# A change to a kernel

A Trainium2 kernel in raw Bass. Each change is traced through the code before it is run; then its result is given, and at the end why.

## The inputs

From the reference program:

~~~python
kernel_name = 'mk_xattn_seq_d1_seqx_r2_432b35'
~~~

The reference program's inputs, by name, type and shape:

~~~text
x: float32 [16, 256, 512]
ctx_1024: float32 [16, 256, 512]
fside_BxSx2_0: float32 [16, 256, 2]
fside_BxS2x2_0: float32 [16, 256, 2]
mask_BxS2_bf1: bool [16, 256]
L0_xattn_q_norm_g: float32 [512]
L0_xattn_q_norm_b: float32 [512]
L0_xattn_kv_norm_g: float32 [512]
L0_xattn_kv_norm_b: float32 [512]
L0_xattn_in_proj_w: float32 [1536, 512]
L0_xattn_in_proj_b: float32 [1536]
L0_xattn_out_proj_w: float32 [512, 512]
L0_xattn_out_proj_b: float32 [512]
L0_xattn_spatial_scale: float32 [16]
L0_xattn_spatial_offset: float32 [16]
L0_xattn_mlp_norm_g: float32 [512]
L0_xattn_mlp_norm_b: float32 [512]
L0_xattn_mlp_w1: float32 [2048, 512]
L0_xattn_mlp_b1: float32 [2048]
L0_xattn_mlp_w2: float32 [512, 2048]
L0_xattn_mlp_b2: float32 [512]
~~~

## The kernel

This version passes the check below. Parts that the changes do not touch are left out, as marked.

~~~python
import itertools
import math
from contextlib import ExitStack
import concourse.bass as bass
from concourse import mybir
F32 = mybir.dt.float32
F16 = mybir.dt.float16
BF16 = mybir.dt.bfloat16
U8 = mybir.dt.uint8
ALU = mybir.AluOpType
ACT = mybir.ActivationFunctionType
AX = mybir.AxisListType
# ... lines 13 to 16 left out
PASSES = ((HI, HI), (HI, LO), (LO, HI))
# ... lines 18 to 24 left out
        self.engine, self.reached = engine, {}
    def wait_ge(self, sem, value):
        if value > self.reached.get(id(sem), 0):
            self.reached[id(sem)] = value
            self.engine.wait_ge(sem, value)
def due(slot, first, every, count):
    k, rest = divmod(slot - first, every)
    return (k,) if rest == 0 and 0 <= k < count else ()
def build_block(nc, x, ctx, tok_xy, q_xy, mask, w_qkv, w_o, w_1, w_2, cols, b_o, b_2, sp_scale, sp_offset, out, w2_dram):
    B, L, D = x.shape
    T = ctx.shape[1]
    H = sp_scale.shape[1]
# ... lines 37 to 40 left out
    HG, HPG = H // 4, 4
    MT = FF // P
    N_ITEMS = B * H
    N_HG = B * HG
    N_TILES = B * LC
    SCORE_SCALE = float(HD) ** -0.5
    assert (B, L, T, D, HD, KT, HG, MT) == (16, 256, 256, 512, 32, 4, 4, 16)
    es = ExitStack()
    with es:
        ARENA, ARENA_END = 16512, 229344
        at, top = {}, [ARENA]
# ... lines 52 to 65 left out
        q_neg = sb("q_neg", [P, B * LC * 2], F32)
# ... lines 67 to 133 left out
        c_stage = [[sb(f"c_stage{i}_{half_of}", [P, 2, D], F32, off) for half_of, off in enumerate(halves)] for i, halves in enumerate((
            (at["p_nat"], at["p_nat"] + HALF_STAGE), (at["hid"], at["x1"] + HALF_STAGE), (at["hid"] + HALF_STAGE, at["u"] + HALF_STAGE),
            (at["x1"], at["w_2"]), (at["hT"], at["u"])))]
        w_2_made = [sb(f"w_2_made{i}", [P, 2, D], F16, off) for i, off in enumerate((
            at["hT"] + HALF_STAGE, at["hT"] + HALF_STAGE + D * 4, at["x1"] + KT * D * 4))]
        mask_f32 = sb("mask_f32", [B, T], F32, at["attnT"] + HG * L * 2 + 4 * T)
# ... lines 140 to 144 left out
        mask_u8 = sb("mask_u8", [B, T], U8, at["attnT"] + HG * L * 2)
        cols_sq = sb("cols_sq", [P, cols.shape[1]], F32, at["attnT"] + HG * L * 2 + T)
        mask_row = sb("mask_row", [B, T], F16, at["attnT"] + HG * L * 2 + 2 * T)
# ... lines 148 to 159 left out
        DMA = 16
        G_Q, B_Q, G_KV, B_KV, B_IN, G_M, B_M, B_1 = 0, 4, 8, 12, 16, 28, 32, 36
        SEC_Q, SEC_K, SEC_V, SEC_O = range(4)
        ITEM, GROUP, BATCH = 1, HPG, H
# ... lines 164 to 182 left out
        N_STEPS = B * MT
        LAST_CHUNK = B * N_CHUNKS - 1
# ... lines 185 to 189 left out
        s_xhi, s_xlo, s_xt = sem("s_xhi"), sem("s_xlo"), sems("s_xt", 4)
# ... lines 191 to 233 left out
        def run_groups(run):
            first = 2 * run % HG
            return slice(first, first + 2)
# ... lines 237 to 240 left out
        def n_tile(b, n):
            return 4 * b + n + 1
# ... lines 243 to 250 left out
        def qk_at(slot, first):
            yield from (G for G in due(slot, first, GROUP, N_HG) if G != 1)
            if slot == first + GROUP + 1:
                yield 1
# ... lines 255 to 257 left out
        V_PROJ, O_PROJ, H_APPLY = (0, 4), (22, 23), (24, 25)
        def of_batch(slot, steady):
            for tt in range(LC):
                for b in range(B):
                    if slot == steady[tt] + BATCH * b + (b == B - 1):
                        yield b, tt
        def v_at(slot, tt, by):
            return [b for b in range(B) if slot == V_PROJ[tt] + by + BATCH * b + ((3, 1)[tt] if b == 0 else 0)]
        def behind(slots, by):
            return tuple(at + by for at in slots)
# ... lines 268 to 270 left out
        for slot in range(FIRST_SLOT, LAST_SLOT):
            for tt in range(2):
                vo_uses += [("v", b, tt) for b in due(slot, V_PROJ[tt], BATCH, B)]
            vo_uses += [("o", b, tt) for b, tt in of_batch(slot, O_PROJ)]
# ... lines 275 to 277 left out
        vo_before = dict(zip(in_vo[1:], in_vo))
        def vo_empty(use):
            if use not in vo_before:
                return s_qklo, n_qk(0, 1)
            kind, b, n = vo_before[use]
            if kind == "o":
                return s_x1, n_half(b, n)
            return v_ready(b, n)
        x_rows = x.rearrange("b (c p) d -> (b c) p d", p=P)
        c_rows = ctx.rearrange("b (c p) d -> (b c) p d", p=P)
        out_rows = out.rearrange("b (c p) d -> (b c) p d", p=P)
        ps_bias = {SEC_K: ps_down[0], SEC_Q: ps_down[1], SEC_V: ps_pv}
        ROWS = 32 * (KT - 1) + 1
        ps_bias_1, ps_tot = ps_up[1], ps_up[0]
        MIX = {0: 0, 1: 1, 2: 0, 4: 2, 5: 2, 6: 2, 7: 2}
        BIASED = (0, 1, 2, 4, 5, 6, 7)
        spread_of = ps_up[1][:, 0:3 * P]
        def gram_of(w):
            return ps_tot[:, P:2 * P]
        def of_tensor(w):
            return slice(13 + w, 14 + w)
        fill = attnT[:, HI, 0:2, :]
        mask_kept = stack[97:97 + B, 0, 0, 0, :]
        def row_of(sec):
            return row_q if sec == SEC_Q else row_kv
        def bias_rows(bank):
            return bank[0:ROWS, 0:P]
        def bias_turned(bank, c):
            return bank[:, c * P:c * P + ROWS]
        def bias_columns(bank, c):
            return bank[:, c * P:(c + 1) * P].rearrange("p (q r) -> p q r", q=KT)[:, :, 0]
        def pair(which):
            return slice(2 * which, 2 * which + 2)
        def at_tile(slot, steady, *early):
            for b, slots in enumerate(early):
                yield from ((b, n) for n in range(4) if slot == slots[n])
            for n in range(4):
                for b in due(slot, steady[n] + BATCH * len(early), BATCH, B - len(early)):
                    yield b + len(early), n
        def at_pair(slot, steady, *early):
            for b, slots in enumerate(early):
                yield from ((b, which) for which in range(2) if slot == slots[which])
            for which in range(2):
                for b in due(slot, steady[which] + BATCH * len(early), BATCH, B - len(early)):
                    yield b + len(early), which
        def after_first(slot, steady, second):
            if slot == second:
                yield 1
            for b in due(slot, steady + BATCH, BATCH, B - 2):
                yield b + 2
        def x_parts(b, n):
            return (x_first if b == 0 and n >= 2 else x_nat)[:, n % 2, :, :]
        def xT_of(b, which):
            return xT[:, (2 * b + which) % XT_RING, :, :, :]
        def query_side(G):
            return 1 - G % 2
        def qk_of(G, which):
            place = 1 if which else 2 * (G % 2)
            his = slice(1, 3) if which else slice(0, 2)
            bank = ps_vo[:, 0:L] if (G, which) == (0, 1) else ps_qk[:, which * L:(which + 1) * L]
            return bank, qk_parts[:, his, place, :], qk_parts[:, 0 if which else 2, place, :]
        def qk_bias(G, which):
            sec = SEC_Q if which else SEC_K
            return bias_qkv[:, sec * KT + G % HG:sec * KT + G % HG + 1]
        def w_src(sec):
            src = w_o if sec == SEC_O else w_qkv[:, sec * D:(sec + 1) * D]
            return src.rearrange("(k p) n -> p k n", p=P)
        def c_half(n, half_of):
            if n < N_CHUNKS:
                rows = w_1[2 * half_of * P:(2 * half_of + 2) * P, n * D:(n + 1) * D]
            else:
                m = KT * (n - N_CHUNKS) + 2 * half_of
                rows = w_2[m * P:(m + 2) * P, :]
            return rows.rearrange("(k p) n -> p k n", p=P)
        STAGE_OF = (0, 1, 2, 3, 4, 2, 1, 0)
        def staged(n, k):
            return c_stage[STAGE_OF[n]][k // 2][:, k % 2, :]
        def whole_of(w, k):
            sec = {AT[s]: s for s in range(4)}.get(w)
            return staged(w - AT_W1, k) if sec is None else w_stage[sec][:, k, :]
        def upper_halves(w, k):
            return whole_of(w, k).bitcast(BF16).rearrange("p (n two) -> p n two", two=2)[:, :, 1]
        def n_staged(n):
            return DMA * (n // C_STAGES + 1)
        def w2_stage(s):
            return w_2_sb[:, s % W2_RING, :, :].bitcast(F32).rearrange("p w n -> p (w n)")
        def w2_made(s):
            return w_2_made[s % W2_RING][:].bitcast(F32).rearrange("p w n -> p (w n)")
        def n_made(s):
            return DMA * (s // W2_RING + 1)
        def steps_at(slot, first, every, count):
            for k in range(count):
                if slot == first + every * k + (every * k >= N_STEPS - MT):
                    yield k
# ... lines 372 to 374 left out
        def sync_program(engine):
            e, gate = engine, Gate(engine)
            def load_tile(b, n):
                gate.wait_ge(s_xlo, n_tile(b - 1, n))
# ... lines 379 to 408 left out
            def x_turn(b, n):
                gate.wait_ge(s_xlo, n_tile(b, n))
                if n < 2:
                    gate.wait_ge(s_qk, n_qk(4 * (b - 2) + 3, 1))
                else:
                    gate.wait_ge(s_qk, n_qk(4 * (b - 1) + 3, 0))
                    gate.wait_ge(s_v, n_half(b - 1, 1))
                e.dma_start_transpose(xT_of(b, n // 2)[:, n % 2, :, :], x_parts(b, n).rearrange("p w d -> p (w d)")).then_inc(s_xt[n], DMA)
# ... lines 417 to 444 left out
            def load_w2_last():
                gate.wait_ge(s_qk, 2 * N_HG)
                gate.wait_ge(s_v, 2 * B)
# ... lines 448 to 464 left out
                if n >= C_STAGES:
                    gate.wait_ge(s_wlo, n_piece(stage, 2 * half_of + 1))
                    gate.wait_ge(s_brow, 3 + stage + 1)
                e.dma_start(c_stage[stage][half_of][:], c_half(n, half_of)).then_inc(s_wc[stage][half_of], DMA)
            def store_w2(s):
                gate.wait_ge(s_wlo, n_piece(N_CHUNKS, s))
                e.dma_start(w2_dram[s], w2_made(s)).then_inc(s_w2st[s % W2_RING], DMA)
            def load_small():
                e.dma_start(scale_neg[:], sp_scale.to_broadcast([P, H])).then_inc(s_small, DMA)
                e.dma_start(offset_sb[:], sp_offset.to_broadcast([P, H])).then_inc(s_small, DMA)
                e.dma_start(q_neg[:], q_xy).then_inc(s_small, DMA)
            def load_mask():
                e.dma_start(mask_u8[:], mask).then_inc(s_mask, DMA)
            def load_out_bias():
                e.dma_start(b_o_sb[:], b_o.to_broadcast([P, D])).then_inc(s_bo, DMA)
            def load_mlp_bias():
                e.dma_start(b_2_sb[:], b_2.to_broadcast([P, D])).then_inc(s_b2, DMA)
            for slot in range(FIRST_SLOT, LAST_SLOT + 1):
                if slot == -32:
                    e.dma_start(cols_sb[:], cols).then_inc(s_cols, DMA)
                for sec, at_slot in ((SEC_K, -31), (SEC_Q, -29)):
                    if slot == at_slot:
                        load_quarters(sec)
                for sec, at_slot in ((SEC_V, -18), (SEC_O, -14)):
                    if slot == at_slot:
                        load_weight(sec)
                if slot == -28:
                    load_small()
                    load_coordinates(0)
                    load_mask()
                if slot == 0:
                    load_out_bias()
                if slot == 6:
                    load_mlp_bias()
                if slot == -17:
                    keep_mask()
                if slot == -16:
                    for ring in range(STACK_RING):
                        mask_copy(ring)
                for G in qk_at(slot, QK_PROJ + 4):
                    stack_copies(G)
                for i in due(slot, 4 + FIRST, ITEM, SPLIT):
                    p_turn(FIRST + i)
                for b, n in at_tile(slot, (-18, -17, -9, -8), (-27, -26, -20, -19), (5, 6, 8, 9), (14, 15, 23, 24)):
                    x_turn(b, n)
                for b, tt in of_batch(slot, behind(H_APPLY, 2)):
                    h_turn(b, tt)
                for s in due(slot, 22, ITEM, MT):
                    store_w2(s)
                for s in due(slot, DOWN - 2, ITEM, LAST_STEP):
                    load_w2(s)
                if slot == DOWN - 2 + LAST_STEP - MT:
                    load_w2_last()
                for b, n in at_tile(slot, (-33, -32, -21, -20), (-32, -32, -32, -32), (-2, -1, 2, 3), (6, 7, 11, 12)):
                    load_tile(b, n)
                for b in after_first(slot, -3, 1):
                    load_coordinates(b)
                for tt in range(LC):
                    for b in due(slot, 18 + tt, BATCH, B):
                        load_residual(2 * b + tt)
                    for b in due(slot, DOWN + MT + 2 + tt, BATCH, B):
                        if 2 * b + tt < N_TILES - 1:
                            store_out(2 * b + tt)
                        else:
                            store_last()
                for n in range(2 * N_CHUNKS):
                    for half_of in range(2):
                        if slot == CHUNK_AT[n][half_of]:
                            load_chunk(n, half_of)
            for ring in range(X1_RING):
                last = (N_TILES - 1 - ring) // X1_RING
                e.wait_ge(s_store[ring], DMA * (last + (2 if ring == (N_TILES - 1) % X1_RING else 1)))
        def tensor_program(engine):
            e, gate = engine, Gate(engine)
            def weight_bias(sec, pieces=range(KT)):
                gate.wait_ge(s_cols, DMA)
                b_ln = B_Q if sec == SEC_Q else B_KV
                if sec == SEC_V:
                    gate.wait_ge(s_row, ROW_Q)
                for k in pieces:
                    if sec == SEC_V:
                        gate.wait_ge(s_w[0], DMA)
                    else:
                        gate.wait_ge((s_wk if sec == SEC_K else s_wq)[k], DMA)
                    for q in range(KT):
                        mm = e.matmul(ps_bias[sec][32 * q:32 * q + 1, 0:P], cols_sb[:, b_ln + k:b_ln + k + 1], w_stage[sec][:, k, q * P:(q + 1) * P],
                                      start=(k == 0), stop=(k == KT - 1))
                if k == KT - 1:
                    mm.then_inc(s_brow)
            def turn_bias(sec):
                gate.wait_ge(s_row, AT[sec] + 1)
                gate.wait_ge(s_id, ID_EYE)
                e.transpose(bias_turned(ps_bias[sec], 1), row_of(sec)[0:ROWS, :], ident[0:ROWS, 0:ROWS]).then_inc(s_bturn)
            def turn_bias_1():
                gate.wait_ge(s_row, ROW_1)
                for c in range(N_CHUNKS):
                    mm = e.transpose(bias_turned(ps_bias_1, c), rows_1[0:ROWS, c * P:(c + 1) * P], ident[0:ROWS, 0:ROWS])
                mm.then_inc(s_bturn)
            def w1_bias(c, k):
                gate.wait_ge(s_wc[STAGE_OF[c]][k // 2], n_staged(c))
                for q in range(KT):
# ... lines 566 to 610 left out
            def qk_project():
                for G in range(N_HG):
                    b, hg = divmod(G, HG)
                    for which, sec in ((0, SEC_K), (1, SEC_Q)):
                        for tt in range(LC):
                            gate.wait_ge(s_xt[2 * which + tt], DMA * (b + 1))
# ... lines 617 to 620 left out
                        for k in range(KT):
                            if G == 0:
                                gate.wait_ge(s_wpart[sec], k + 1)
                            for wp, xp in PASSES:
                                last = (k, wp, xp) == (KT - 1,) + PASSES[-1]
                                mm = e.matmul(qk_of(G, which)[0], w_sec[sec][:, wp, k, hg * P:(hg + 1) * P],
                                              xT_of(b, which)[:, :, xp * KT + k, :], start=(k, wp, xp) == (0, 0, 0), stop=last)
                                if last:
                                    mm.then_inc(s_qk)
                                yield
            def vo_project():
                for use in vo_uses:
                    kind, b, tt = use
                    if kind == "v":
                        gate.wait_ge(s_xt[tt], DMA * (b + 1))
# ... lines 636 to 641 left out
                    for k in range(KT):
                        for xp, wp in PASSES:
                            first, last = (k, xp, wp) == (0, 0, 0), (k, xp, wp) == (KT - 1,) + PASSES[-1]
                            if kind == "v":
                                mm = e.matmul(bank[:], xT_of(b, 0)[:, tt, xp * KT + k, :],
                                              w_sec[SEC_V][:, wp, k, :], start=first, stop=last)
                            else:
                                mm = e.matmul(bank[:], attnT[:, xp, k, tt * P:(tt + 1) * P],
                                              w_sec[SEC_O][:, wp, k, :], start=first, stop=last)
                            if last:
                                mm.then_inc(s_v if kind == "v" else s_o)
                            yield
# ... lines 654 to 691 left out
            def attend(run):
# ... lines 693 to 699 left out
                for g in range(2):
                    for n, (tc, pp, vp) in enumerate(rounds):
# ... lines 702 to 720 left out
            def mlp_down(s):
# ... lines 722 to 727 left out
                for tt in range(LC):
                    if m == 0:
                        gate.wait_ge(s_out, 2 * (b - 1) + tt + 1)
                    for hp, wp in PASSES:
                        left, first, last = hid[:, chunk % HID_RING, i, hp, tt * P:(tt + 1) * P], (m, hp, wp) == (0,) + PASSES[0], (m, hp, wp) == (MT - 1,) + PASSES[-1]
                        if 2 * b + tt == N_TILES - 1:
                            for part in range(2):
                                mm = e.matmul(last_banks[part][:, 0:HALF], left, w_2_sb[:, s % W2_RING, wp, part * HALF:(part + 1) * HALF], start=first, stop=last)
                        else:
                            mm = e.matmul(ps_down[tt][:], left, w_2_sb[:, s % W2_RING, wp, :], start=first, stop=last)
# ... lines 738 to 762 left out
            for slot in range(FIRST_SLOT, LAST_SLOT + 1):
# ... lines 764 to 766 left out
                for at_slot, count in ((-30, 1), (-29, 3), (-28, 1)):
                    if slot == at_slot:
# ... lines 769 to 773 left out
                for sec, pieces, at_slot in ((SEC_K, range(2), -30), (SEC_K, range(2, KT), -29), (SEC_Q, range(KT), -27), (SEC_V, range(KT), 0)):
                    if slot == at_slot:
# ... lines 776 to 806 left out
                vo_ready += STEPS * len(list(of_batch(slot, O_PROJ)))
                if list(of_batch(slot, O_PROJ)):
                    o_left = 2 * STEPS if list(of_batch(slot, O_PROJ))[0][1] == 0 else o_left
# ... lines 810 to 833 left out
        def scalar_program(engine):
# ... lines 835 to 858 left out
            def w2_hi(s):
                c, m = divmod(s, CH)
                gate.wait_ge(s_gs, GS[AT_W2 + c])
                gate.wait_ge(s_w2st[s % W2_RING], n_made(s) - DMA)
                gate.wait_ge(s_bturn, ROW_1)
                e.activation(w_2_made[s % W2_RING][:, HI, :], staged(N_CHUNKS + c, m), ACT.Copy, scale=w_2_scale[:, c:c + 1]).then_inc(s_whi)
            def v_hi(b, tt):
                gate.wait_ge(s_v, n_half(b, tt))
                if b < 2:
                    e.activation(v_whole[:, b, tt, :], ps_vo[:], ACT.Copy).then_inc(s_vhi)
                    return
                gate.wait_ge(s_pv, attended(H * (b - 1) - 1))
                e.activation(v_parts[:, b % 2, tt, HI, :], ps_vo[:], ACT.Copy).then_inc(s_vhi)
            def qk_hi(G, which):
                gate.wait_ge(s_qk, n_qk(G, which))
                read_by = G - 1 if which else G - 2
                if read_by == 0:
                    gate.wait_ge(s_head0, 2 * DMA)
                if read_by >= 0:
                    gate.wait_ge(s_stack[read_by % STACK_RING], n_stack(read_by))
                gate.wait_ge(s_bcol, BIAS_Q if which else BIAS_K)
                src, hi, _ = qk_of(G, which)
                twice = src.rearrange("p (o l) -> p o l", o=1).to_broadcast([P, 2, L])
                e.activation(hi, twice, ACT.Identity, bias=qk_bias(G, which)).then_inc(s_qkhi)
            def exps(i):
                ring = i % SOFT_RING
                gate.wait_ge(s_inv, min((i - SOFT_RING) // 2 + 1, FIRST // 2))
                gate.wait_ge(s_one, n_summed((i - SOFT_RING) // 2))
                for lc in range(LC):
                    gate.wait_ge(s_max, 2 * i + lc + 1)
                    e.activation(soft[:, ring, lc, :], soft[:, ring, lc, :], ACT.Exp, scale=-1.0, bias=neg_max[:, ring, lc:lc + 1],
                                 accum_out=row_sum[:, ring, lc:lc + 1]).then_inc(s_exp)
            def scaled_sums(k):
                pair_of = slice(2 * k % SOFT_RING, 2 * k % SOFT_RING + 2)
                gate.wait_ge(s_exp, 4 * k + 4)
                gate.wait_ge(s_inv, k - SOFT_RING // 2 + 1)
                e.activation(row_one[:, pair_of, :], row_sum[:, pair_of, :], ACT.Copy, scale=1.0 / P_SCALE).then_inc(s_one)
            def whole(i):
                gate.wait_ge(s_turn, i + 1)
                gate.wait_ge(s_pv, attended(i - PT_RING))
                e.activation(pT_whole[:, i % PT_RING, :, :].rearrange("p c l -> p (c l)"), ps_down[i % 2][:], ACT.Copy).then_inc(s_whole)
            def attn_hi(run):
                gate.wait_ge(s_pv, attended(RUN * run + RUN - 1))
                gate.wait_ge(s_o, n_half(2 * run // HG - 1, 1))
                e.activation(attnT[:, HI, run_groups(run), :], run_bank(), ACT.Copy, scale=p_unit(run)).then_inc(s_ahi)
            def first_x_hi(n):
                gate.wait_ge(s_ap, n + 1)
                e.activation(x_parts(0, n)[:, HI, :], raw[:, n, :], ACT.Copy).then_inc(s_xhi0)
            def weight_hi_first(sec):
                gate.wait_ge(s_gs, GAINED_Q if sec == SEC_Q else GS[AT[sec]])
                for k in range(KT):
                    e.activation(w_sec[sec][:, HI, k, 0:P], w_stage[sec][:, k, 0:P], ACT.Copy, scale=gain[:, sec, k:k + 1]).then_inc(s_fhi)
            def dist_square(b, c):
                gate.wait_ge(s_xy, DMA * (b + 1))
                gate.wait_ge(s_cst, 1)
                gate.wait_ge(s_bias, H * (b - DIST_RING + 1))
                gate.wait_ge(s_d2, b)
                gate.wait_ge(s_hlo, 2 * (b - 2))
                for lc in range(LC):
                    dst = (dist[:, b % DIST_RING, lc, :], sq[:, lc, :])[c]
                    col = (b * LC + lc) * 2 + c
                    e.activation(dst, tok_rows[:, c, :], ACT.Square, bias=q_neg[:, col:col + 1]).then_inc(s_sq)
            def dist_sqrt(b):
                gate.wait_ge(s_d2, b + 1)
                d = dist[:, b % DIST_RING, :, :]
                e.activation(d, d, ACT.Sqrt).then_inc(s_dist)
            def up_out(s):
                chunk, i = divmod(s, CH)
                gate.wait_ge(s_m1, s + 1)
                gate.wait_ge(s_hidlo, chunk - U_RING + 1)
                gate.wait_ge(s_gs, GS[AT_W1 + 3])
                gate.wait_ge(s_bcol, BIAS_1)
                gate.wait_ge(s_wlo, n_piece(5, KT - 1))
                e.activation(u[:, chunk % U_RING, i, :], ps_up[s % 2][:, 0:L], ACT.Identity, scale=up_scale[:, chunk % N_CHUNKS:chunk % N_CHUNKS + 1],
                             bias=bias_1[:, s % MT:s % MT + 1]).then_inc(s_u)
            def mlp_gelu(chunk):
                gate.wait_ge(s_u, CH * (chunk + 1))
                tile = u[:, chunk % U_RING, :, :]
                e.activation(tile, tile, ACT.Gelu).then_inc(s_gelu)
            def mlp_gelu_last(part):
                gate.wait_ge(s_u, CH * LAST_CHUNK + (part + 1) * CH // 2)
                tile = u[:, LAST_CHUNK % U_RING, half_chunk(part), :]
                e.activation(tile, tile, ACT.Gelu).then_inc(s_gelu)
            for slot in range(FIRST_SLOT, LAST_SLOT + 1):
                if slot == -32:
                    columns_square()
                for n in range(4):
                    if slot == -30 + n:
                        first_x_hi(n)
                for k in due(slot, 2 + FIRST, 2, SPLIT // 2):
                    scaled_sums(FIRST // 2 + k)
                for which in range(2):
                    for G in qk_at(slot, QK_PROJ + 2 * which + 1):
                        if not 0 <= slot < UP:
                            qk_hi(G, which)
                for run in due(slot, ATTEND + 1, RUN, N_RUNS):
                    if slot >= UP:
                        attn_hi(run)
                for i in due(slot, 4, ITEM, FIRST):
                    whole(i)
                for i in due(slot, 0, ITEM, N_ITEMS):
                    exps(i)
                for which in range(2):
                    for G in qk_at(slot, QK_PROJ + 2 * which + 1):
                        if 0 <= slot < UP:
                            qk_hi(G, which)
                for run in due(slot, ATTEND + 1, RUN, N_RUNS):
                    if slot < UP:
                        attn_hi(run)
                for s in steps_at(slot, UP, 1, N_STEPS):
                    up_out(s)
                for tt in range(TC):
                    for b in v_at(slot, tt, 2):
                        v_hi(b, tt)
                for sec, at_slot in ((SEC_K, -26), (SEC_Q, -19), (SEC_V, 1)):
                    if slot == at_slot:
                        bias_row(sec)
                if slot == 17:
                    bias_rows_1()
                for sec, at_slot in ((SEC_K, -26), (SEC_Q, -20)):
                    if slot == at_slot:
                        weight_hi_first(sec)
                for half_of in due(slot, 0, ITEM, 2):
                    weight_hi(SEC_V, range(2 * half_of, 2 * half_of + 2))
                for half_of in due(slot, 2, ITEM, 2):
                    weight_hi(SEC_O, range(2 * half_of, 2 * half_of + 2))
                if slot == -4:
                    dist_sqrt(0)
                for c in range(2):
                    if slot == -25:
                        dist_square(0, c)
                    for b in after_first(slot, -1 + c, 7 + c):
                        dist_square(b, c)
                for step in due(slot, 4, ITEM, MT):
                    w1_hi(*divmod(step, KT))
                for s in due(slot, 20, ITEM, MT):
                    w2_hi(s)
                for chunk in steps_at(slot, UP + CH - 1, CH, LAST_CHUNK):
                    mlp_gelu(chunk)
                for part in due(slot, UP + CH * LAST_CHUNK + 2, CH // 2, 2):
                    mlp_gelu_last(part)
                for b in after_first(slot, 2, 10):
                    dist_sqrt(b)
        def vector_program(engine):
            e, gate = engine, Gate(engine)
            def column_sums():
                gate.wait_ge(s_colsq, 1)
                e.tensor_reduce(sums[:, 0:13], cols_sq[:].rearrange("p (s k) -> p s k", k=KT), AX.X, ALU.add).then_inc(s_colsum)
            def mix_columns():
                gate.wait_ge(s_tot, 1)
                for n, (g, shift) in enumerate(((2, 3), (0, 1), (7, 8))):
                    e.scalar_tensor_tensor(out=mix[:, n:n + 1], in0=ps_tot[:, shift:shift + 1], scalar=1.0 / D, in1=sums[:, g:g + 1],
                                           op0=ALU.mult, op1=ALU.add).then_inc(s_mix)
                e.tensor_scalar(bias_d[:], ps_tot[:, 4:13], 1.0 / D, None, ALU.mult).then_inc(s_mix)
            def mix_largest():
                gate.wait_ge(s_spread, 1)
                e.tensor_reduce(mix_top[:], spread_of.rearrange("p (n q) -> p n q", n=3), AX.X, ALU.max).then_inc(s_top)
            def diagonal(w):
                gate.wait_ge(s_gram, w + 1)
                gate.wait_ge(s_id, ID_EYE)
                gate.wait_ge(s_wh, w)
                e.scalar_tensor_tensor(out=diag_out[:], in0=gram_of(w), scalar=1.0, in1=ident[:], op0=ALU.mult, op1=ALU.mult,
                                       accum_out=ssq[:, w:w + 1]).then_inc(s_wh)
            def square_norm(w):
                gate.wait_ge(s_tot, w + 2)
                mine, square = norm2[:, w:w + 1], ps_tot[:, of_tensor(w)]
                if w in BIASED:
                    bias = {AT[s]: s for s in (SEC_K, SEC_Q, SEC_V)}.get(w, 5 + w - AT_W1)
                    gate.wait_ge(s_mix, 4)
                    e.tensor_scalar(mine, square, bias_d[:, bias:bias + 1], TINY, ALU.add, ALU.max).then_inc(s_n2)
                else:
                    e.tensor_scalar(mine, square, TINY, None, ALU.max).then_inc(s_n2)
            def gains(w):
                gate.wait_ge(s_pow, w + 1)
                mine, my_inv = norm[:, w:w + 1], inv[:, w:w + 1]
                e.reciprocal(my_inv, mine).then_inc(s_invw)
                gate.wait_ge(s_invw, w + 1)
                if w < AT[SEC_O]:
                    sec = {AT[s]: s for s in (SEC_K, SEC_Q, SEC_V)}[w]
                    g = G_Q if sec == SEC_Q else G_KV
                    e.tensor_scalar(gain[:, sec, :], cols_sb[:, g:g + KT], my_inv, W_SCALE, ALU.mult, ALU.mult).then_inc(s_gs)
                    if sec != SEC_V:
                        e.tensor_scalar(b_scale[:, sec:sec + 1], my_inv, A_SCALE, None, ALU.mult).then_inc(s_gs)
                elif w == AT[SEC_O]:
                    e.tensor_scalar(factor[:, 2:3], my_inv, W_SCALE_WIDE, None, ALU.mult).then_inc(s_gs)
                    e.scalar_tensor_tensor(out=factor[:, 3:4], in0=mine, scalar=1.0 / (A_SCALE * W_SCALE_WIDE),
# ... lines 1045 to 1139 left out
            def norm_stats(b, n):
                gate.wait_ge(s_raw[n], DMA * (b + 1))
                gate.wait_ge(s_ag, n_tile(b - 1, n))
                e.bn_stats(stats[:, n, :], raw[:, n, :]).then_inc(s_st)
            def norm_aggregate(b, n):
                gate.wait_ge(s_st, n_tile(b, n))
                gate.wait_ge(s_ap, n_tile(b - 1, n))
                e.bn_aggr(mean_var[:, n, :], stats[:, n, :]).then_inc(s_ag)
            def norm_eps(b, which):
                gate.wait_ge(s_ag, n_tile(b, 2 * which + 1))
                gate.wait_ge(s_ap, n_tile(b - 1, 2 * which + 1))
                e.tensor_scalar(shift[:, pair(which)], mean_var[:, pair(which), 0], -1.0, None, ALU.mult)
                e.tensor_scalar(var_eps[:, pair(which)], mean_var[:, pair(which), 1], LN_EPS, None, ALU.add).then_inc(s_ve)
            def x_lo(b, n):
                gate.wait_ge(*((s_xhi, n_tile(b - 1, n)) if b else (s_xhi0, n + 1)))
                e.tensor_tensor(x_parts(b, n)[:, LO, :], raw[:, n, :], x_parts(b, n)[:, HI, :], ALU.subtract).then_inc(s_xlo)
            def h_lo(b, tt):
                gate.wait_ge(s_hhi, n_half(b, tt))
                e.tensor_tensor(h_nat[:, tt, LO, :], x1_n[:], h_nat[:, tt, HI, :], ALU.subtract).then_inc(s_hlo)
# ... lines 1159 to 1225 left out
            def mlp_out_last():
                gate.wait_ge(s_xb2, N_TILES)
                for n, (bank, t, at_col) in enumerate(((ps_down[0][:], N_TILES - 2, slice(0, D)), (last_banks[0][:, 0:HALF], N_TILES - 1, slice(0, HALF)),
# ... lines 1229 to 1237 left out
            for slot in range(FIRST_SLOT, LAST_SLOT + 1):
# ... lines 1239 to 1242 left out
                for tt in range(LC):
                    for b in due(slot, DOWN + MT, BATCH, B - 1):
# ... lines 1245 to 1268 left out
                    small_negate()
                if slot == -23:
                    masks()
                    bias_column(SEC_K)
                if slot == -7:
                    score_factors()
                    small_scale()
                if slot == -6:
                    bias_column(SEC_Q)
                if slot == 3:
                    bias_v_spread()
                if slot == 7:
                    bias_out()
                if slot == 21:
                    bias1_columns()
                for b, tt in of_batch(slot, H_APPLY):
                    add_residual(b, tt)
                    h_stats(b, tt)
                for i in due(slot, 3 + FIRST, ITEM, SPLIT):
                    p_lo(FIRST + i)
                for which in range(2):
                    for G in qk_at(slot, QK_PROJ + 2 * which + 1):
                        if not 0 <= slot < UP:
                            qk_lo(G, which)
                for run in due(slot, ATTEND + 1, RUN, N_RUNS):
                    if slot >= UP:
                        attn_lo(run)
                for chunk in steps_at(slot, UP + CH + 1, CH, LAST_CHUNK):
                    hid_lo(chunk)
                for part in due(slot, UP + CH * LAST_CHUNK + 4, CH // 2, 2):
                    hid_lo_last(part)
                if slot == DOWN + N_STEPS + 1:
                    mlp_out_last()
                for sec, pieces, at_slot in ((SEC_K, range(2), -25), (SEC_K, range(2, KT), -24), (SEC_Q, range(KT), -20)):
                    if slot == at_slot:
                        weight_lo_first(sec, pieces)
                for sec, pieces, at_slot in ((SEC_K, range(2), -6), (SEC_K, range(2, KT), -4), (SEC_Q, range(2), -3), (SEC_Q, range(2, KT), 0)):
                    if slot == at_slot:
                        weight_lo_rest(sec, pieces)
                for half_of in due(slot, 1, ITEM, 2):
                    weight_lo(SEC_V, range(2 * half_of, 2 * half_of + 2))
                for half_of in due(slot, 3, ITEM, 2):
                    weight_lo(SEC_O, range(2 * half_of, 2 * half_of + 2))
                for b, n in at_tile(slot, (-19, -18, -10, -9), (-29, -28, -27, -27), (4, 5, 7, 8), (13, 14, 22, 23)):
                    x_lo(b, n)
                for b, tt in of_batch(slot, behind(H_APPLY, 1)):
                    h_lo(b, tt)
                for step in due(slot, 5, ITEM, MT):
                    w1_lo(*divmod(step, KT))
                for s in due(slot, 21, ITEM, MT):
                    w2_lo(s)
                for which in range(2):
                    for G in qk_at(slot, QK_PROJ + 2 * which + 1):
                        if 0 <= slot < UP:
                            qk_lo(G, which)
                for run in due(slot, ATTEND + 1, RUN, N_RUNS):
                    if slot < UP:
                        attn_lo(run)
                for tt in range(LC):
                    for b in due(slot, V_PROJ[tt] + 2, BATCH, B):
                        if b >= 2:
                            v_lo(b, tt)
        def gpsimd_program(engine):
            e, gate = engine, Gate(engine)
            def norm_root(w):
                gate.wait_ge(s_n2, w + 1 if w < N_W else N_W + 4)
                gate.wait_ge(s_id, ID_HALF)
                e.tensor_tensor(norm[:, w:w + 1], norm2[:, w:w + 1], half[:, 0, 0:1], ALU.pow).then_inc(s_pow)
            def norm_rstd(b, which):
                gate.wait_ge(s_ve, n_pair(b, which))
                gate.wait_ge(s_id, ID_HALF)
                gate.wait_ge(s_ap, n_tile(b - 1, 2 * which + 1))
                e.tensor_tensor(rstd[:, pair(which)], var_eps[:, pair(which)], half[:, 1, 0:2], ALU.pow).then_inc(s_rs)
            def h_rstd(b, tt):
                t = 2 * b + tt
                gate.wait_ge(s_hve, t + 1)
                gate.wait_ge(s_hap, t - 1)
                e.tensor_tensor(rstd[:, 4 + tt:5 + tt], var_eps[:, 4 + tt:5 + tt], half[:, 1, 0:1], ALU.pow).then_inc(s_hrs)
            def norm_apply(b, n):
                gate.wait_ge(s_rs, n_pair(b, n // 2))
                e.tensor_scalar(raw[:, n, :], raw[:, n, :], shift[:, n:n + 1], rstd[:, n:n + 1], ALU.add, ALU.mult).then_inc(s_ap)
            def h_apply(b, tt):
                t = 2 * b + tt
                gate.wait_ge(s_hrs, t + 1)
                gate.wait_ge(s_hlo, t)
                gate.wait_ge(s_d2, min(b + 3, B))
                e.tensor_scalar(x1_n[:], x1[:, t % X1_RING, :], shift[:, 4 + tt:5 + tt], rstd[:, 4 + tt:5 + tt], ALU.add, ALU.mult).then_inc(s_hap)
            def x_hi(b, n):
                gate.wait_ge(s_ap, n_tile(b, n))
                if b == 1 and n < 2:
                    gate.wait_ge(s_xt[n], DMA)
                elif n < 2:
                    gate.wait_ge(s_xt[n + 2], DMA * b)
                elif b > 0:
                    gate.wait_ge(s_xt[n - 2], DMA * (b + 1))
                e.tensor_scalar(x_parts(b, n)[:, HI, :], raw[:, n, :], 1.0, 1.0, ALU.mult, ALU.mult).then_inc(s_xhi)
# ... lines 1365 to 1426 left out
            e.memset(one[:], 1.0).then_inc(s_id)
            e.memset(half[:, 0, :], 0.5).then_inc(s_id)
            e.memset(half[:, 1, :], -0.5).then_inc(s_id)
            gate.wait_ge(s_id, ID_HALF)
            e.memset(fill, 1.0).then_inc(s_id)
            gate.wait_ge(s_id, ID_FILL)
            for ring in range(STACK_RING):
                e.memset(stack[96:97, ring, :, query_side(ring), :], 1.0).then_inc(s_id)
            gate.wait_ge(s_id, ID_STACK)
            e.memset(ident[:], 1.0).then_inc(s_id)
            gate.wait_ge(s_id, ID_EYE - 1)
            e.affine_select(ident[:], ident[:], pattern=[[-1, P]], compare_op=ALU.is_equal, fill=0.0, base=0, channel_multiplier=1).then_inc(s_id)
            for slot in range(FIRST_SLOT, LAST_SLOT + 1):
                for w in range(AT[SEC_V]):
                    if slot == NORM[w]:
                        norm_root(w)
                if slot == 31:
                    norm_root(N_W)
                for b, which in at_pair(slot, (-28, -16), (-30, -29), (3, 5), (11, 16)):
                    norm_rstd(b, which)
                for b, n in at_tile(slot, (-27, -24, -16, -15), (-30, -30, -29, -29), (3, 4, 5, 6), (11, 12, 16, 17)):
                    norm_apply(b, n)
                for b, n in at_tile(slot, (-20, -19, -11, -10), (FIRST_SLOT - 1,) * 4, (3, 4, 6, 7), (12, 13, 21, 22)):
                    if (b, n // 2) != (1, 1):
                        x_hi(b, n)
                for b, tt in of_batch(slot, behind(H_APPLY, 1)):
                    h_hi(b, tt)
                for i in due(slot, -2, ITEM, N_ITEMS):
                    bias_tile(i)
                for i in due(slot, 2, ITEM, N_ITEMS):
                    if i < FIRST:
                        p_normalise(i)
                    else:
                        p_hi(i)
                for n, at_slot in ((2, 6), (3, 7)):
                    if slot == at_slot:
                        x_hi(1, n)
                for w in range(AT[SEC_V], N_W):
                    if slot == NORM[w]:
                        norm_root(w)
                for sec, pieces, at_slot in ((SEC_K, range(KT), -23), (SEC_Q, range(2), -21), (SEC_Q, range(2, KT), -2)):
                    if slot == at_slot:
                        weight_hi_rest(sec, pieces)
                if slot == -22:
                    dist_sum(0)
                for b in after_first(slot, 1, 9):
                    dist_sum(b)
                for chunk in steps_at(slot, UP + CH, CH, LAST_CHUNK):
                    hid_hi(chunk)
                for part in due(slot, UP + CH * LAST_CHUNK + 3, CH // 2, 2):
                    hid_hi_last(part)
                for tt in range(LC):
                    for b in due(slot, (20, 23)[tt], BATCH, B):
                        add_b_o(2 * b + tt)
                    for b in due(slot, (29, 40)[tt], BATCH, B):
                        add_b_2(2 * b + tt)
                for b, tt in of_batch(slot, H_APPLY):
                    h_rstd(b, tt)
                    h_apply(b, tt)
        block = es.enter_context(nc.Block())
        block.sync(sync_program)
        block.scalar(scalar_program)
        block.vector(vector_program)
        block.gpsimd(gpsimd_program)
        block.tensor(tensor_program)
def kernel(**inputs):
    import numpy as np
    import concourse.bacc as bacc
    from concourse.bass_utils import run_bass_kernel_spmd
    a = {k.replace("L0_xattn_", ""): np.asarray(v) for k, v in inputs.items()}
    x = a["x"]
    B, L, D = x.shape
    def columns(v):
        return v.reshape(-1, P).T
    lay = {
        "x": x,
        "ctx": a["ctx_1024"],
        "tok_xy": a["fside_BxS2x2_0"].transpose(0, 2, 1),
        "q_xy": a["fside_BxSx2_0"].reshape(-1, P, 2).transpose(1, 0, 2).reshape(P, -1),
        "mask": a["mask_BxS2_bf1"].view(np.uint8),
        "w_qkv": a["in_proj_w"].T,
        "w_o": a["out_proj_w"].T,
        "w_1": a["mlp_w1"].T,
        "w_2": a["mlp_w2"].T,
        "cols": np.concatenate([columns(a[n]) for n in (
            "q_norm_g", "q_norm_b", "kv_norm_g", "kv_norm_b", "in_proj_b", "mlp_norm_g", "mlp_norm_b", "mlp_b1")], axis=1),
        "b_o": a["out_proj_b"].reshape(1, -1),
        "b_2": a["mlp_b2"].reshape(1, -1),
        "sp_scale": a["spatial_scale"].reshape(1, -1),
        "sp_offset": a["spatial_offset"].reshape(1, -1),
# ... lines 1517 to 1523 left out
    x1 = nc.dram_tensor("x1_scratch", (B * L // P, P, D), F32).ap()
    build_block(nc, *aps, out, x1)
    return run_bass_kernel_spmd(nc, [arrays], core_ids=[0]).results[0]["out_0"]
~~~

## The check

Each version is built for the chip and then run in the instruction-level simulator with its race detector on. The run must end, and the outputs must be finite and agree with the reference within bounds. A version can fail by a data race, a semaphore race, a deadlock, NaN or inf, wrong values, a read of memory that it has not written, or a refusal by the build. The simulator fills memory that was never written with NaN and refuses most reads of bytes that still belong to an earlier tile. The race detector takes semaphore waits and drains, with what follows from them, as order. Queue order serves between TensorE's matmuls and transposes, except in the row-tile case below; on another engine it does not order a compute instruction's write after an earlier compute instruction's read, whatever the distance. It also counts as data races, when nothing orders them, two engines on one PSUM bank and 32-partition quadrant, reads included; two matmuls from different row tiles of one tiling mode into one bank and quadrant; and two Pool instructions in which different Q7 cores both read or both write the same 16 partitions, the cores being counted from each operand's start partition. A wait on an engine's compute instruction covers its earlier compute instructions. Most reads of SBUF or PSUM bytes last written under another tensor's name are refused, padding included.

## Change 1, to the kernel above

~~~diff
--- before.py
+++ after.py
@@ -506,7 +506,8 @@
                 for i in due(slot, 4 + FIRST, ITEM, SPLIT):
                     p_turn(FIRST + i)
                 for b, n in at_tile(slot, (-18, -17, -9, -8), (-27, -26, -20, -19), (5, 6, 8, 9), (14, 15, 23, 24)):
-                    x_turn(b, n)
+                    if (b, n) != (0, 1):
+                        x_turn(b, n)
                 for b, tt in of_batch(slot, behind(H_APPLY, 2)):
                     h_turn(b, tt)
                 for s in due(slot, 22, ITEM, MT):
@@ -901,6 +902,9 @@
                 gate.wait_ge(s_pv, attended(RUN * run + RUN - 1))
                 gate.wait_ge(s_o, n_half(2 * run // HG - 1, 1))
                 e.activation(attnT[:, HI, run_groups(run), :], run_bank(), ACT.Copy, scale=p_unit(run)).then_inc(s_ahi)
+            def second_x_turn():
+                gate.wait_ge(s_xlo, n_tile(0, 1))
+                e.dma_start_transpose(xT_of(0, 0)[:, 1, :, :], x_parts(0, 1).rearrange("p w d -> p (w d)")).then_inc(s_xt[1], DMA)
             def first_x_hi(n):
                 gate.wait_ge(s_ap, n + 1)
                 e.activation(x_parts(0, n)[:, HI, :], raw[:, n, :], ACT.Copy).then_inc(s_xhi0)
@@ -945,6 +949,8 @@
                 for n in range(4):
                     if slot == -30 + n:
                         first_x_hi(n)
+                if slot == -28:
+                    second_x_turn()
                 for k in due(slot, 2 + FIRST, 2, SPLIT // 2):
                     scaled_sums(FIRST // 2 + k)
                 for which in range(2):
~~~

### Trace

1. The diff, in order:
   - Sync: `x_turn(b, n)` is skipped for (0, 1).
   - Scalar: a new `second_x_turn` waits `s_xlo >= n_tile(0, 1)`, reads `x_parts(0, 1)`, writes `xT_of(0, 0)[:, 1]` and adds 16 to `s_xt[1]`.
   - Scalar: the call comes at slot -28, after `first_x_hi(2)`.

2. Which slot lost the transpose? In `at_tile(slot, steady, *early)` the second tuple belongs to b = 0, so its tiles turn at -27, -26, -20, -19. Tile (0, 1) left slot -26. Tiles for b = 1 are at 5, 6, 8, 9, and b = 3 starts at -18 + 48 = 30. Every tile is still turned once. 16 batches give `s_xt[1]` the same total of 256.

3. Which waits went with the block? For (0, 1), `x_turn` held `s_xlo >= 4*0+1+1 = 2` and `s_qk >= n_qk(-5, 1)`. The definition of `n_qk` is left out, but group -5 does not exist and this is the first use of the ring. The `s_xlo` wait is kept at 2. On Sync, the next printed turn, (0, 2), waits for 3. `load_tile(1, 0)` at -2 needs 1, already passed by turn (0, 0). No printed load in between relies on the lost 2.

4. Are the source bytes written? `first_x_hi(1)` at -29 writes HI and increments `s_xhi0`. `x_lo(0, 1)` at Vector slot -28 waits `s_xhi0 >= 2`, writes LO and brings `s_xlo` to 2. The new wait therefore covers LO directly and HI through Vector. Names and views equal those of the removed call.

5. Can Scalar block the work it waits for? Its order is hi(0), hi(1), hi(2), the new wait, then hi(3) at -27. `x_lo(0, 0)` and `x_lo(0, 1)` need `s_xhi0` 1 and 2, both issued ahead. `first_x_hi(2)` needs `s_ap >= 3`, reached by Pool's `norm_apply(0, 2)` at -29, whose `norm_rstd(0, 1)` is also at -29. `x_lo(0, 2)` at -27 needs hi(2), ahead of the wait. `weight_hi_first(SEC_K)`, `bias_row` and `dist_square(0)` follow at -26 and -25. Some Vector lines through -28 are omitted, but no printed one needs those later Scalar results. No cycle is visible.

6. Can an increment from another queue meet the wait for 16 on `s_xt[1]`? The next producer is Sync's turn (1, 1) at slot 6, which waits `s_xlo >= 6`. The sixth `s_xlo` is `x_lo(1, 1)`, which waits `s_xhi >= n_tile(0, 1) = 2`. Batch 0 uses `s_xhi0`, so the second `s_xhi` is `x_hi(1, 1)`, and that waits `s_xt[1] >= 16`. All 16 increments of the Scalar DMA therefore precede the next 16. Middle and last batches have only Sync as producer. The mixed increments cannot be confused.

7. Is the source overwritten early? The first new writer of `x_nat[:, 1]` is that same `x_hi(1, 1)`, behind `s_xt[1] >= 16`. The LO half follows through `s_xhi`. `raw` is not read by the transpose.

8. Are the destination and its readers ordered? Turn (0, 0) writes `[:, 0]` and the new one `[:, 1]`, which are disjoint. K projection waits `s_xt[0]` and `s_xt[1]` for `DMA*(b+1)`. V projection for tt = 1 waits `s_xt[1]`. Both still count complete data, and a later turn into the ring remains behind `s_qk` and the printed waits.

9. Is the operand legal on Scalar? The Trainium skill, DMA page, allows plain transpose from SP and ACT, both HWDGE. The target is SBUF and the view is unchanged from Sync's. The tile allocation lines are omitted.

10. Are two transpose streams in flight together? Turn (0, 0) leaves Sync after `s_xlo >= 1`; the new one leaves Scalar after 2, with no wait on `s_xt[0]`. Turn (0, 2) on Sync waits for `s_xlo` 3, not `s_xt[1]`. Overlap is possible. The same DMA page says that two transposing streams in flight can silently corrupt both destinations, with good status and full semaphores. On silicon this is a real fault. The stated check is a simulator whose listed conflicts concern overlapping memory, PSUM banks, row tiles and Pool cores. These two transposes share no bytes, and crossbar use is not listed.

11. The riskiest new access is the Scalar transpose overlapping Sync's. Its source read is closed by `gate.wait_ge(s_xlo, n_tile(0, 1))` and `gate.wait_ge(s_xt[n], DMA)` in `x_hi`. The crossbar overlap stays open for the chip, and would surface as a race if the simulator models it. By the stated rules the forecast is a pass, with that reservation.

Verdict before the run: it passes the check (chance of passing: 66 in 100).

### Result

The version failed with a data race.

~~~text
RaceCondition: Serialization hazard (transpose DMA then transpose DMA): the earlier instruction completes at semaphore $117 >= 16 and engine Activation has only waited for $117 >= 0 when the current instruction issues; two descriptor streams (different issuing engines or SWDGE queues) may have crossbar transposes in flight at the same time. On trn2 both complete with status ok while whole source rows can land in the wrong columns of both destinations. Make that engine wait for the value the earlier instruction completes at, its full completion count: a smaller count, or waiting only until the earlier instruction has issued, is not enough.
Earlier instruction:
I-162 :  SP DmaTransposeAnt wait:S[s_xlo]>=1 out=[dt.float16@xT_79_set:[[6144, 128], [128, 8], [1, 128]]] in=[dt.float16@x_nat_78_set:[[2048, 128], [1, 1024]]] tile_src_rows=16 tile_src_cols=128  update:S[s_xt0]+=16
Current instruction:
I-2127 : ACT DmaTransposeAnt wait:S[s_xlo]>=2 out=[dt.float16@xT_79_set+1024:[[6144, 128], [128, 8], [1, 128]]] in=[dt.float16@x_nat_78_set+1024:[[2048, 128], [1, 1024]]] tile_src_rows=16 tile_src_cols=128  update:S[s_xt1]+=16
~~~

## Trying a fix

Step 10 found it: the message's SP transpose is turn (0, 0), completing at `s_xt0` 16 (semaphore $117), and its Activation transpose is `second_x_turn`, which has waited for 0. Scalar needs that full count; Sync's turn (0, 2) likewise needs `s_xt[1]` at 16.

~~~diff
--- before.py
+++ after.py
@@ -408,4 +408,6 @@
                 e.dma_start(mask_kept, mask_row[:]).then_inc(s_mkept, DMA)
             def x_turn(b, n):
+                if (b, n) == (0, 2):
+                    gate.wait_ge(s_xt[1], DMA)
                 gate.wait_ge(s_xlo, n_tile(b, n))
                 if n < 2:
@@ -904,4 +906,5 @@
                 e.activation(attnT[:, HI, run_groups(run), :], run_bank(), ACT.Copy, scale=p_unit(run)).then_inc(s_ahi)
             def second_x_turn():
+                gate.wait_ge(s_xt[0], DMA)
                 gate.wait_ge(s_xlo, n_tile(0, 1))
                 e.dma_start_transpose(xT_of(0, 0)[:, 1, :, :], x_parts(0, 1).rearrange("p w d -> p (w d)")).then_inc(s_xt[1], DMA)
~~~

Scalar now starts after turn (0, 0) has landed, and Sync's next transpose, (0, 2), after Scalar's has landed; later Sync transposes follow it. Turn (0, 0) needs only `x_lo(0, 0)`, and Scalar's needs nothing that Sync issues after (0, 2), so no cycle shows. The next increments of both semaphores come behind `x_hi(1, 0)` and `x_hi(1, 1)`, which wait for 16. Left-out lines of Sync are the remaining risk. Chance of passing: 91 in 100.

The patched version passed the check.

The pass confirms that the two full-count waits satisfy the check in both directions; the patched version was not run on a chip. The patch cures the fault and keeps the Activation transpose. It gives up the overlap with Sync's transposes. The `(0, 2)` hunk was never tested alone. "needs only `x_lo(0, 0)`" skips the printed `s_qk` wait with `n_qk(-5, 1)`, whose definition is left out; it likely asks for nothing.

## Why change 1 failed

The deciding rule comes from the message and from the Trainium skill's DMA page: a later stream's first transpose must wait for the earlier stream's full completion count. Both say that whole source rows can land in wrong columns with status ok, so a chip would be harmed too, though not in every run. Before the change every turn of `x` was issued from Sync, and the page defines the transposes issued from SP as one stream.

The trace in hindsight. Step 10 found the exact pair and the missing wait: "with no wait on `s_xt[0]`". It then dismissed the hazard because "crossbar use is not listed". That treated the check's list of conflicts as complete for hardware hazards, which nothing printed states. The DMA page gives this as a software rule with measured corruption, so a failure was the better forecast. Step 11 kept the reservation that the simulator might model the overlap, but rested the pass on memory accesses and on the wait in `x_hi`, which orders later Pool writes and not the two transposes.

Step 10 also named Sync's turn (0, 2), which waits for `s_xlo` 3 and not for `s_xt[1]`. That is the pair in the other direction. The run that failed reported the first pair alone, and the patched version closes both. The counts in steps 2, 5 and 6 (slot 30, Pool slot -29, the sixth `s_xlo` behind `s_xt[1] >= 16`) recount correctly.

To carry over. When DMA transposes, or gathers with transpose, are issued on more than one descriptor stream, check that each switch between the streams is behind a wait for the other stream's full completion count, even where sources and destinations share no bytes.
